# A change to a kernel

A Trainium2 kernel in raw Bass. Each change is traced through the code before it is run; then its result is given, and at the end why.

## The inputs

From the reference program:

~~~python
kernel_name = 'mk_seq_postln_d1_jaxref_r8_d1e1ea'
~~~

The reference program's inputs, by name, type and shape:

~~~text
L0_attn_x: float32 [2, 1024, 256]
L0_attn_wq_w: float32 [256, 256]
L0_attn_wq_b: float32 [256]
L0_attn_wk_w: float32 [64, 256]
L0_attn_wk_b: float32 [64]
L0_attn_wv_w: float32 [64, 256]
L0_attn_wv_b: float32 [64]
L0_attn_cp_w: float32 [256, 256]
L0_attn_cp_b: float32 [256]
L0_ffn_gate_w: float32 [16, 256]
L0_ffn_gate_b: float32 [16]
L0_ffn_w1_shared: float32 [256, 176]
L0_ffn_w2_shared: float32 [176, 256]
L0_ffn_w3_shared: float32 [256, 176]
L0_ffn_w1_routed: float32 [16, 256, 176]
L0_ffn_w2_routed: float32 [16, 176, 256]
L0_ffn_w3_routed: float32 [16, 256, 176]
~~~

## The kernel

This version passes the check below. Parts that the changes do not touch are left out, as marked.

~~~python
from contextlib import ExitStack
import concourse.bass as bass
import numpy as np
from concourse import mybir
F32 = mybir.dt.float32
F32R = mybir.dt.float32r
BF16 = mybir.dt.bfloat16
U16 = mybir.dt.uint16
U32 = mybir.dt.uint32
ALU = mybir.AluOpType
ACT = mybir.ActivationFunctionType
AX_X = mybir.AxisListType.X
P = 128
B, T, C = 2, 1024, 256
NH, G = 16, 4
NKV = NH // G
HD = C // NH
KVW = NKV * HD
KC = C // P
TT = T // P
HALF = 512
NHALF = T // HALF
TH = HALF // P
NE, HID, TOPK = 16, 176, 4
# ... lines 25 to 28 left out
EPS = 1e-5
NEG = -1e30
I32 = mybir.dt.int32
GROUPS = B * T // HALF
# ... lines 33 to 39 left out
assert NHALF * NKV == TT
NREST = 4
WLOADQ, WLOADK, WLOADS1, WLOADS2 = 2, 5, 3, 4
WARM = 9
NT = B * TT
# ... lines 45 to 53 stand in the diff
EARLY = 4
NFULL = ((GROUPS - 1) * HALF * TOPK - NE * (P - 1)) // P // 4 * 4
NPAIR = NRP + NSHP
# ... lines 57 to 69 stand in the diff
NK = len(HEADGROUPS)
def max_units(q):
# ... lines 72 to 111 left out
    after = {("wA", 0, 3): [("evac", 0)]}
# ... lines 113 to 118 left out
    after[("wU", 2)] = [("pv", NK // B - 1, len(exp_steps(1)) - 1)]
    after[("wU", 5)] = [("qload", s) for s in range(NK // 2)]
    after[("wU", 7)] = [("pv", 11, len(exp_steps(HEADGROUPS[11][1])) - 1)]
    after[("wU", 9)] = [("pv", 13, len(exp_steps(HEADGROUPS[13][1])) - 1)]
# ... lines 123 to 139 left out
    for u, _ in weight_units():
# ... lines 141 to 156 left out
STEPS_LATE = rows_steps()
LATE = [item for step in STEPS_LATE for item in step]
# ... lines 159 to 162 left out
def count(*kinds):
    return {item: n + 1 for n, item in enumerate(i for i in SEQ + LATE if i[0] in kinds)}
S_NO, T_NO = count(*S_KINDS), count(*T_KINDS)
LAST_NORM = [i for i in SEQ if i[0] == "norm"][-1]
BEFORE_LATE = {"S": sum(i[0] in S_KINDS for i in SEQ), "T": sum(i[0] in T_KINDS for i in SEQ)}
PV_NO, EVAC_NO = count("pv"), count("evac")
PROJ_NO, CP_NO, LN_NO = count("proj"), count("cp"), count("ln")
# ... lines 170 to 176 stand in the diff
BASE, TOP = 16512, 229344
CONSTS, MASKS = 15, 10
ONES_PAIR = 1.0019378662109375
QAT = (1, 2, 0)
BOUNDED = "counted on the chip from 16 experts and 80 tiles"
WORDER = [i[1:] for i in SEQ if i[0] == "wsplit"]
AORDER = [u for u in WORDER if u[0] != "wB"]
BORDER = [u for u in WORDER if u[0] == "wB"]
def attention_moe(nc, x, wq_w, wq_b, wk_w, wk_b, wv_w, wv_b, cp_w, cp_b, gate_w, gate_b,
                  w1_shared, w2_shared, w3_shared, w1_routed, w2_routed, w3_routed,
                  rot_q, rot_k, expert_of, iota_e, out):
    xs_dram = nc.dram_tensor("xs_scratch", (NX * REG, ROW), F32, kind="Internal").ap()
    y4_dram = nc.dram_tensor("y4_scratch", (FAR, C), F32, kind="Internal").ap()
    ctx = ExitStack()
    with ctx:
        def sem(name):
            return ctx.enter_context(nc.semaphore(name))
        def pb(name, shape, dt=F32, stack=ctx):
# ... lines 195 to 201 stand in the diff
            assert place[0] <= TOP, name
            return t
        ident = sb("ident", [P, P])
        ident_b = sb("ident_b", [P, P], BF16)
        mask_b = sb("mask_b", [P, P], BF16)
# ... lines 207 to 218 stand in the diff
        iota_b = sb("iota_b", [P, NE])
        regb = sb("regb", [P, NE])
        m128 = sb("m128", [P, NE])
        one16 = sb("one16", [P, NE])
        base = sb("base", [P, NE])
# ... lines 224 to 226 left out
        top = sb("top", [P, TH, 8])
        idx = sb("idx", [P, TH, 8], U32)
# ... lines 229 to 234 left out
        slotu = sb("slotu", [P, GROUPS, TH, TOPK], U32)
# ... lines 236 to 240 left out
        E_b = sb("E_b", [P, NTILE])
# ... lines 242 to 247 left out
        st1 = sb("st1", [P, 6])
        mv1 = sb("mv1", [P, 3, 2])
        ve1 = sb("ve1", [P, 3, 1])
# ... lines 251 to 257 stand in the diff
        mv2 = sb("mv2", [P, NSHP, 2, 2])
        ve2 = sb("ve2", [P, NSHP, 2])
        rs2 = sb("rs2", [P, NSHP, 2])
# ... lines 261 to 276 stand in the diff
        at_wA = place[0]
        wA = sb("wA", [P, NX, 2, C], F32R)
        weights = place[0]
        wB = sb("wB", [P, NX, C], F32R)
        wU = sb("wU", [P, NX, 2, KC, 2 * HID], F32R)
        place[0] = at_wA
        wA_raw = sb("wA_raw", [P, NX, 2, C])
# ... lines 284 to 291 stand in the diff
        assert place[0] <= weights_end
        place[0] = weights
# ... lines 294 to 315 left out
        place[0] = wU_at + 9 * slot - 2 * G * HALF * 2 - KC * 3 * T * 2
# ... lines 317 to 324 left out
        cpT = sb("cpT", [P, KC, C])
        assert place[0] <= weights_end, (place[0], weights_end)
# ... lines 327 to 333 stand in the diff
        psX = pb("psX", [P, 2, KC, P], F32, moe)
        psH = pb("psH", [P, 2, HALF], F32, moe)
        psG = pb("psG", [P, 2, 2, P], F32, moe)
        psR2 = pb("psR2", [P, HALF], F32, moe)
# ... lines 338 to 347 left out
        s_const = sem("s_const")
# ... lines 349 to 353 left out
        s_Sfree = sem("s_Sfree")
# ... lines 355 to 369 left out
        s_rs1 = sem("s_rs1")
        s_x1 = sem("s_x1")
# ... lines 372 to 379 stand in the diff
        s_pool = sem("s_pool")
        s_w = {u: sem("s_wld_" + "_".join(map(str, u))) for u in WORDER + LASTU}
# ... lines 382 to 385 left out
        s_wlob = sem("s_wlob")
# ... lines 387 to 391 left out
        s_xs = [sem(f"s_xs{i}") for i in range(NXS)]
        s_xT = sem("s_xT")
        s_xh = sem("s_xh")
        s_xl = sem("s_xl")
        s_up = sem("s_up")
        s_h1 = sem("s_h1")
        s_z = sem("s_z")
        s_tanh = sem("s_tanh")
        s_g = sem("s_g")
# ... lines 401 to 407 left out
        s_ysc = [sem(f"s_ysc{i}") for i in range(NYS)]
        s_y4a = [sem(f"s_y4a_{i}") for i in range(NSHP)]
        s_y4b = [sem(f"s_y4b_{i}") for i in range(NSHP)]
        s_sum = sem("s_sum")
        s_added = sem("s_added")
        s_shift = sem("s_shift")
        s_st2 = sem("s_st2")
        s_var2 = sem("s_var2")
        s_rstd2 = sem("s_rstd2")
# ... lines 417 to 426 stand in the diff
            return m < EARLY or m >= EARLY + NRP
        def shared_pair(m):
# ... lines 429 to 441 stand in the diff
                return [a[:, u[1]:u[2], n, :] for a, n in ((wA, 0), (wA, 1), (wA_raw, 1))]
            return [a[:, u[1], n, :, :] for a, n in ((wU, 0), (wU, 1), (wU_raw, 1))]
        def loads_of(u):
            return {"wA": 2 if u[1] == 0 else 1, "wB": 4 if u[1] == 0 else 2, "wU": 2}[u[0]]
        @block.sync
        def _(sp):
            def xload(b, half):
                t0 = b * T + half * HALF
# ... lines 450 to 549 left out
            def pads(e0):
                if e0 == 0:
                    sp.wait_ge(s_bi, 1)
                _, rows = nc.values_load_multi_w_load_instructions(
# ... lines 554 to 562 left out
            for n in range(NRP):
# ... lines 564 to 567 left out
                if 2 * n == NFULL:
                    sp.wait_ge(s_Sfree, S_NO[("list", 1)])
                    sp.wait_ge(s_scat[GROUPS - 1], 16 * TH * TOPK)
                    sp.wait_ge(s_pad, 16 * NX)
                if n % 2 == 0:
# ... lines 573 to 587 stand in the diff
            for i in range(NYS):
                sp.wait_ge(s_ysc[i], 16 * len([n for n in range(MOST) if n // 2 % NYS == i]))
            y4_rows = y4_dram.rearrange("(i p k) c -> p i (k c)", p=P, k=TOPK)
            for n in range(NSHP):
                for i, s in ((2 * n, s_y4a[n]), (2 * n + 1, s_y4b[n])):
                    sp.dma_start(y4[:, i, :, :].rearrange("p k c -> p (k c)"), y4_rows[:, i, :]).then_inc(s, 16)
# ... lines 594 to 599 left out
        def _(pool):
            chain = [0]
            def link(ins):
                chain[0] += 1
                ins.then_inc(s_pool, 1)
                pool.wait_ge(s_pool, chain[0])
            for m in (ident, ident_b, mask_b, padrow):
                nc.gpsimd.memset(m[:, :], 0.0).then_inc(s_const, 1)
            for m in (tri_b, ones_b):
                nc.gpsimd.memset(m[:, :], 1.0).then_inc(s_const, 1)
            pool.wait_ge(s_const, 6)
            for m in (ident, ident_b):
                nc.gpsimd.affine_select(out=m[:, :], in_=m[:, :], compare_op=ALU.not_equal, fill=1.0, base=0,
                                        pattern=[[-1, P]], channel_multiplier=1).then_inc(s_const, 1)
            nc.gpsimd.affine_select(out=mask_b[:, :], in_=mask_b[:, :], compare_op=ALU.is_ge, fill=NEG, base=0,
                                    pattern=[[-1, P]], channel_multiplier=1).then_inc(s_const, 1)
# ... lines 616 to 627 stand in the diff
            nc.gpsimd.iota(j128[:, :], pattern=[[0, 1]], base=0, channel_multiplier=P,
                           allow_small_or_imprecise_dtypes=True).then_inc(s_const, 1)
            nc.gpsimd.memset(KS[1][:, :, :].bitcast(F32), ONES_PAIR).then_inc(s_ones[1], 1)
            nc.gpsimd.memset(V[1][:, :, :, HD:2 * HD], 1.0).then_inc(s_ones[1], 1)
            def scatter_rows(b, q, n):
# ... lines 633 to 661 stand in the diff
                if kind == "split":
                    _, b, m, half = item
                    n = PROJ_NO[("proj", b, m, half)] - 1
                    rows = KVW if m == 0 else P
                    part = (kp if m == 0 else qp[:, m - 1, :, :])[:, :, half * HALF:(half + 1) * HALF]
                    pool.wait_ge(s_part2, n + 1)
                    nc.gpsimd.tensor_tensor(part[:, 2, :], rest[0:rows, n % NREST, :], part[:, 1, :], ALU.subtract).then_inc(s_part3, 1)
                elif kind == "norm":
# ... lines 670 to 674 left out
                    row = x1[:, tile_of(b, i), :]
                    nc.gpsimd.tensor_tensor(row, row, cpb_b[:, :], ALU.add).then_inc(s_res, 1)
                elif item in SEL_NO:
                    _, k, n, _ = item
                    pool.wait_ge(s_Tfree, T_NO[item])
                    blk = prob[:, (PV_NO[("pv", k, n)] - 1) % NPROB, :, 0:P]
                    nc.gpsimd.affine_select(out=blk, in_=blk, compare_op=ALU.is_ge, fill=0.0, base=0,
                                            pattern=[[0, G], [1, P]], channel_multiplier=-1).then_inc(s_diag, 1)
# ... lines 683 to 723 left out
            for n in range(NRP):
                send(n)
                if NSCAT + n < TH * TOPK:
                    scatter_rows(B - 1, NHALF - 1, NSCAT + n)
            def token_rows(n, t):
                i = 2 * n + t
                pool.wait_ge((s_y4a, s_y4b)[t][n], 16)
                link(nc.gpsimd.tensor_tensor(y4[:, i, 0:2, :], y4[:, i, 0:2, :], y4[:, i, 2:4, :], ALU.add))
                link(nc.gpsimd.tensor_tensor(y4[:, i, 0, :], y4[:, i, 0, :], y4[:, i, 1, :], ALU.add))
# ... lines 733 to 747 stand in the diff
                act.dma_start(bq_n[:, m:m + 1], wq_b[m * P:(m + 1) * P].rearrange("(p a) -> p a", a=1)).then_inc(s_wk, 16)
# ... lines 749 to 752 left out
            def run(item):
# ... lines 754 to 756 left out
                if kind == "st":
                    _, k, n, h = item
                    c0 = exp_steps(HEADGROUPS[k][1])[n][1]
                    step = PV_NO[("pv", k, n)] - 1
# ... lines 761 to 806 left out
                elif kind == "split":
                    _, b, m, half = item
                    n = PROJ_NO[("proj", b, m, half)] - 1
                    rows = KVW if m == 0 else P
                    part = (kp if m == 0 else qp[:, m - 1, :, :])[:, :, half * HALF:(half + 1) * HALF]
                    act.wait_ge(s_Sfree, S_NO[("proj", b, m, half)])
                    nc.scalar.copy(part[:, 1, :], rest[0:rows, n % NREST, :]).then_inc(s_part2, 1)
                elif kind == "yT":
                    act.wait_ge(s_T, T_NO[item])
                    nc.scalar.copy(yT[:, item[2] % 2, :, :], ps[:, 0:C].rearrange("p (k t) -> p k t", k=KC)).then_inc(s_Tfree, 1)
                elif kind == "ln":
# ... lines 818 to 825 stand in the diff
                    if k:
                        act.wait_ge(s_mrow, 16 * k)
                    act.wait_ge(s_T, T_NO[item])
                    nc.scalar.copy(MT[:, :], ps[0:MROWS * G * TH, :].bitcast(BF16)[:, 0:P]).then_inc(s_Tfree, 1)
                elif kind == "x1T":
                    _, b, i = item
# ... lines 832 to 839 stand in the diff
                    elif h and i % TH == 0:
# ... lines 841 to 850 stand in the diff
                    nc.scalar.activation(lg[:, :, :], lg[:, :, :], ACT.Tanh, scale=0.5).then_inc(s_th, 1)
                elif kind == "wsplit":
                    u = item[1:]
                    act.wait_ge(s_w[u], 16 * loads_of(u))
                    if u[0] == "wB":
                        if u[1]:
                            act.wait_ge(s_wlob, BORDER.index(u))
                        nc.scalar.copy(wBt[KB2:P, 0:u[2] - u[1], :], wB_raw[KB2:P, u[1]:u[2], :])
                        nc.scalar.copy(wB[0:KB2, u[1]:u[2], :], wB_raw[0:KB2, u[1]:u[2], :]).then_inc(s_whi, 1)
                    else:
                        hi, lo, raw = weight_part(u)
                        nc.scalar.copy(hi, raw).then_inc(s_whi, 1)
# ... lines 863 to 889 stand in the diff
                    act.wait_ge(s_down, m - 1)
                nc.scalar.copy(gh[:, m % 2, :, :, :], psG[:, :, :, :]).then_inc(s_gh, 1)
            def scaled(m):
                if shared(m):
                    return
                n = m - EARLY
# ... lines 896 to 899 left out
                for t, done in enumerate((s_y0, s_y1)):
                    nc.scalar.activation(ys[:, n % NYS, t, :], psY[:, t, 0:C], ACT.Identity,
                                         scale=sel[:, n % NSEL, t, 0:1]).then_inc(done, 1)
            act.wait_ge(s_pv, len(PV_NO))
            for i in range(-2, NPAIR + 2):
# ... lines 905 to 916 left out
                if 0 <= i + 1 < NPAIR:
# ... lines 918 to 920 left out
                for u in LAST_AT.get(i, ()):
# ... lines 922 to 930 stand in the diff
        @block.vector
        def _(dve):
            chain = [0]
            def link(ins):
                chain[0] += 1
                ins.then_inc(s_dve, 1)
                dve.wait_ge(s_dve, chain[0])
            nc.vector.memset(KS[0][:, :, :].bitcast(F32), ONES_PAIR).then_inc(s_ones[0], 1)
# ... lines 939 to 955 stand in the diff
                if kind in S_KINDS:
                    dve.wait_ge(s_S, S_NO[item])
                    ps = psR if item in LATE else psS[:, (S_NO[item] - 1) % 4, :]
# ... lines 959 to 968 left out
                if kind == "proj":
                    _, b, m, half = item
                    n = PROJ_NO[item] - 1
                    rows = KVW if m == 0 else P
# ... lines 973 to 1001 left out
                elif kind == "norm":
# ... lines 1003 to 1006 left out
                    if k:
                        dve.wait_ge(s_Sfree, S_NO[("norm", k - 1)])
# ... lines 1009 to 1011 left out
                    nc.vector.tensor_tensor(y[q][:, :, g * KVW:(g + 1) * KVW].rearrange("p i (h d) -> p i h d", h=G),
                                            ps[:, :, :, 0:HD], rc4.to_broadcast([P, TH, G, HD]), ALU.mult).then_inc(s_Sfree, 1)
                elif kind == "cp":
                    _, b, i = item
                    n = CP_NO[item] - 1
# ... lines 1017 to 1026 stand in the diff
                    src = ps[:, C:C + TH * NE] if item in LATE else ps[:, 0:TH * NE]
                    nc.vector.tensor_copy(lg[:, :, :], src.rearrange("p (i e) -> p i e", i=TH)).then_inc(s_Sfree, 1)
# ... lines 1029 to 1037 stand in the diff
                    for i in range(TH):
                        last = nc.vector.max(out=top[:, i, :], in_=lg[:, i, :])
                    link(last)
# ... lines 1041 to 1054 stand in the diff
                    tile_rows(True)
                elif kind == "rank":
                    _, b, q = item
                    h = b * NHALF + q
                    link(nc.vector.tensor_tensor(slotf[:, :, :], ps[:, 0:TH * NE].rearrange("p (i e) -> p i e", i=TH),
                                                 base[:, :].unsqueeze(1).to_broadcast([P, TH, NE]), ALU.add))
                    nc.vector.tensor_tensor(base[:, :], ps[:, TH * NE:TH * NE + NE], base[:, :], ALU.add).then_inc(s_Sfree, 1)
# ... lines 1062 to 1094 left out
            def tile_rows(rest_of):
# ... lines 1096 to 1108 left out
                nc.vector.tensor_copy(rep[:, 1, :], er[:, 3:4].to_broadcast([P, P])).then_inc(s_rep, 1)
# ... lines 1110 to 1114 left out
                    link(nc.vector.tensor_tensor(du[:, :], nu[:, 1:NE + 1], nu[:, 0:NE], ALU.subtract))
            for item in SEQ:
# ... lines 1117 to 1126 stand in the diff
                if m:
                    dve.wait_ge(s_g, m)
                nc.vector.tensor_tensor(z[:, :, :], h1[:, :, :], psH[:, :, HID:2 * HID], ALU.mult).then_inc(s_z, 1)
            def gated(m):
                dve.wait_ge(s_tanh, m + 1)
                dve.wait_ge(s_z, m + 1)
                if m:
# ... lines 1134 to 1142 stand in the diff
                nc.vector.tensor_tensor(gl[:, m % 2, :, :, :], psG[:, :, :, :], gh[:, m % 2, :, :, :].bitcast(F32),
# ... lines 1144 to 1163 stand in the diff
                    return
                dve.wait_ge(s_down, m + 1)
                n = shared_pair(m)
                if n == 0 or n >= EARLY:
                    for h in range(GROUPS - 1 if n == 0 else GROUPS):
                        dve.wait_ge(s_scat[h], 16 * TH * TOPK)
                for t, s in enumerate((s_y0, s_y1)):
                    row = x1[:, 2 * n + t, :]
                    nc.vector.scalar_tensor_tensor(out=row, in0=psY[:, t, 0:C], scalar=0.5, in1=row,
                                                   op0=ALU.mult, op1=ALU.add).then_inc(s, 1)
            for i in range(-2, NPAIR + 2):
# ... lines 1175 to 1178 left out
                if i + 2 < NPAIR:
                    low_rows(i + 2)
                    if not shared(i + 2):
                        if 2 * (i + 2 - EARLY) in (0, NFULL):
                            dve.wait_ge(s_Sfree, S_NO[("list", int(i + 2 > EARLY))])
# ... lines 1184 to 1188 left out
                if 0 <= i < NPAIR:
                    low_gated(i)
                for item in late(i, 1):
# ... lines 1192 to 1228 stand in the diff
            pe.wait_ge(s_const, 6)
            for n in range(WARM):
                mm(psS[:, 0, :], ones_b[:, :], ones_b[:, :].unsqueeze(1).to_broadcast([P, HALF // P, P]), start=True, stop=True)
            pe.wait_ge(s_const, MASKS)
# ... lines 1233 to 1420 left out
            pe.wait_ge(s_Sfree, BEFORE_LATE["S"])
            pe.wait_ge(s_evac, NK)
            experts = {}
# ... lines 1424 to 1438 stand in the diff
            def up(m):
                if m == 0:
                    pe.wait_ge(s_wlo, 1 + max(AORDER.index(u) for u in (("wU", 0), ("wA", 0, 3))))
                    pe.wait_ge(s_wlob, 1)
                if m == EARLY:
                    pe.wait_ge(s_wlo, len(AORDER))
                    pe.wait_ge(s_wlob, len(BORDER))
# ... lines 1446 to 1449 left out
                if not shared(m) and (m - EARLY) % 2 == 0:
                    n = m - EARLY
                    _, e = nc.values_load_multi_w_load_instructions(
# ... lines 1453 to 1456 left out
                if m:
                    pe.wait_ge(s_z, m)
                for t in tiles_of(m):
# ... lines 1460 to 1466 stand in the diff
                pe.wait_ge(s_g, m + 1)
                if m:
# ... lines 1469 to 1518 left out
    half = HD // 2
# ... lines 1520 to 1550 left out
~~~

## The check

Each version is built for the chip and then run in the instruction-level simulator with its race detector on. The run must end, and the outputs must be finite and agree with the reference within bounds. A version can fail by a data race, a semaphore race, a deadlock, NaN or inf, wrong values, a read of memory that it has not written, or a refusal by the build. The simulator fills memory that was never written with NaN and refuses most reads of bytes that still belong to an earlier tile. The race detector takes semaphore waits and drains, with what follows from them, as order. Queue order serves between TensorE's matmuls and transposes, except in the row-tile case below; on another engine it does not order a compute instruction's write after an earlier compute instruction's read, whatever the distance. It also counts as data races, when nothing orders them, two engines on one PSUM bank and 32-partition quadrant, reads included; two matmuls from different row tiles of one tiling mode into one bank and quadrant; and two Pool instructions in which different Q7 cores both read or both write the same 16 partitions, the cores being counted from each operand's start partition. A wait on an engine's compute instruction covers its earlier compute instructions. Most reads of SBUF or PSUM bytes last written under another tensor's name are refused, padding included.

## Change 1, to the kernel above

~~~diff
--- before.py
+++ after.py
@@ -45,9 +45,8 @@
 NX = NE + 1
 KA, KB, KB2 = P, HID - P, 64
 REG = B * T + P
-META = 8
-HALFROW = C + 2 * META
-ROW = HALFROW
+META = 3 * TOPK
+ROW = C + META
 NTILE = 2 * -(-(B * T * TOPK // P + NE) // 2)
 NRP = NTILE // 2
 NSHP = NT // 2
@@ -57,13 +56,17 @@
 LASTR = EARLY + NRP - 1
 MOST = (B * T * TOPK - P) // P + NE
 assert MOST == NTILE - 1
-ADDER = (("pool", "pool"), ("pe", "pe"), ("pool", "dve"), ("pe", "pool"), ("dve", "pe"), ("pool", "pe"), ("dve", "pe"), ("dve", "pe"))
+ADDER = (("pool", "pool"), ("pe", "pe"), ("dve", "pool"), ("pe", "dve"), ("pe", "pool"), ("pe", "dve"), ("pe", "pool"), ("pe", "pe"))
 SUMS = [(n, t) for n in range(NSHP) for t in range(2) if ADDER[n][t] == "pe"]
 FIRST_LATE = [s for s in SUMS if s[0] >= 2][0]
 POOLED = [(n, t) for n in range(NSHP) for t in range(2) if ADDER[n][t] == "pool"]
-POWS_AFTER = {(2, 0): (0, 1), (3, 1): (2, 3), (5, 0): (4,)}
+UNITS = [((n, 0), (n, 1)) for n in range(NSHP - 1)] + [((NSHP - 1, t),) for t in range(2)]
+POWS_AFTER = {(0, 1): (0,), (2, 1): (1, 2), (4, 1): (3, 4)}
+DVE_ORDER = [("sum", 2, 0), ("stat", 0), ("stat", 1), ("shift", 0), ("sum", 3, 1), ("shift", 1), ("stat", 2), ("stat", 3), ("shift", 2),
+             ("sum", 5, 1), ("stat", 4), ("shift", 3), ("shift", 4), ("stat", 5), ("stat", 6), ("shift", 5), ("stat", 7), ("shift", 6),
+             ("stat", 8), ("shift", 7), ("shift", 8)]
 FAR = B * T * TOPK
-NXS, NYS, NSEL = 4, 2, 6
+NXS, NYS, NSEL = 3, 2, 6
 NSCAT = 8
 PAD0 = 5
 HEADGROUPS = [(b, q, g) for b in range(B) for q in range(NHALF) for g in range(NKV)]
@@ -170,7 +173,6 @@
 SEL_NO = {item: n + 1 for n, item in enumerate(
     i for i in SEQ if i[0] == "st" and i[3] == G - 1 and exp_steps(HEADGROUPS[i[1]][1])[i[2]][2])}
 LASTCP = ("cp", B - 1, TT - 1)
-XT_NO = {m: n + 1 for n, m in enumerate(m for m in range(NPAIR) if m < EARLY or m >= EARLY + NRP)}
 UNDER = 5
 LAST_AT = {-2: LASTU[0:1], -1: LASTU[1:3], 0: LASTU[3:UNDER], 1: LASTU[UNDER:]}
 LOWS_AFTER = {1: LASTU[0:1], 2: LASTU[1:2], 3: LASTU[2:]}
@@ -195,7 +197,7 @@
             return stack.enter_context(nc.psum_tensor(name, shape, dt))
         place = [BASE]
         def sb(name, shape, dt=F32):
-            width = 2 if dt in (BF16, U16) else 4
+            width = 2 if dt is BF16 else 4
             size = -(-int(np.prod(shape[1:])) * width // 32) * 32
             t = nc.alloc_sbuf_tensor_at(name, shape, dt, offset=place[0])
             place[0] += size
@@ -207,12 +209,8 @@
         tri_b = sb("tri_b", [P, P], BF16)
         ones_b = sb("ones_b", [P, P], BF16)
         eps_pow = sb("eps_pow", [P, TH])
-        x1 = sb("x1", [P, NT, C])
-        x1p = sb("x1p", [P, TH, 2, HALFROW], U16)
+        x1row = sb("x1row", [P, NT, ROW])
         padrow = sb("padrow", [P, ROW])
-        idf = sb("idf", [P, TH, TOPK])
-        wts = sb("wts", [P, TH, TOPK])
-        dtab = sb("dtab", [P, NT, TOPK])
         cpb_b = sb("cpb_b", [P, C])
         gwT = sb("gwT", [P, KC, NE])
         gb_b = sb("gb_b", [P, NE])
@@ -251,7 +249,6 @@
         rs1 = sb("rs1", [P, 3, 1])
         sh1 = sb("sh1", [P, 3, 1])
         prs = sb("prs", [P, 2, 2, TOPK])
-        xm = sb("xm", [P, NXS, 2, 2, META])
         sel = sb("sel", [P, NSEL, 2, 2])
         dst = sb("dst", [P, NSEL, 2], U32)
         st2 = sb("st2", [P, 2, 6])
@@ -261,16 +258,15 @@
         sh2 = sb("sh2", [P, NSHP, 2])
         work = place[0]
         xh = sb("xh", [P, 2, 2, KC, P], F32R)
-        at_xl = place[0]
-        xl = sb("xl", [P, NXS, 2, KC, P], F32R)
+        xl = sb("xl", [P, 2, 2, KC, P], F32R)
         h1 = sb("h1", [P, 2, HID])
         z = sb("z", [P, 2, HID])
+        t_ = sb("t", [P, 2, HID])
         w_ = sb("w", [P, 2, 2 * P])
         gh = sb("gh", [P, 2, 2, 2, P], F32R)
         gl = sb("gl", [P, 2, 2, 2, P], F32R)
+        x1L = sb("x1L", [P, 2, KC, P])
         work_end = place[0]
-        place[0] = at_xl
-        xsT = sb("xsT", [P, NXS, 2, KC, 2 * P], U16)
         place[0] = work
         prob = sb("prob", [P, NPROB, G, HALF])
         place[0] = max(place[0], work_end)
@@ -284,8 +280,8 @@
         wB_raw = sb("wB_raw", [P, NX, C])
         wU_raw = sb("wU_raw", [P, NX, 2, KC, 2 * HID])
         weights_end = place[0]
+        xs = sb("xs", [P, NXS, 2, ROW])
         ys = sb("ys", [P, NYS, 2, C])
-        x1L = sb("x1L", [P, 2, KC, P])
         moe_end = place[0]
         place[0] = weights_end - NX * 2 * KC * 2 * HID * 4 + 2 * KC * 2 * HID * 4
         y4 = sb("y4", [P, NT, TOPK, C])
@@ -327,7 +323,9 @@
         place[0] = weights_end
         x1T = sb("x1T", [P, KC, HALF])
         wBt = sb("wBt", [P, 3, C], F32R)
-        place[0] = max(place[0], moe_end)
+        assert place[0] <= moe_end
+        place[0] = moe_end
+        r = sb("r", [P, 2, C])
         rc = sb("rc", [P, G * TH])
         moe = ExitStack()
         psR = pb("psR", [P, HALF], F32, moe)
@@ -372,8 +370,6 @@
         s_logits = sem("s_logits")
         s_th = sem("s_th")
         s_pick = sem("s_pick")
-        s_plane = sem("s_plane")
-        s_meta = sem("s_meta")
         s_slot = sem("s_slot")
         s_scat = [sem(f"s_scat{i}") for i in range(GROUPS)]
         s_dve = sem("s_dve")
@@ -417,10 +413,8 @@
         s_norm2 = sem("s_norm2")
         s_out = sem("s_out")
         block = ctx.enter_context(nc.Block())
-        x1f = x1p[:, :, :, :].rearrange("p i h c -> p (i h c)").bitcast(F32).rearrange("p (i h c) -> p i h c", i=TH, h=2)
-        xsf = xsT[:, :, :, :, :].rearrange("p n t k c -> p (n t k c)").bitcast(F32).rearrange(
-            "p (n t k c) -> p n t k c", n=NXS, t=2, k=KC)
-        xs16 = xs_dram.bitcast(U16)
+        x1 = x1row[:, :, 0:C]
+        ID, WT, DT = slice(C, C + TOPK), slice(C + TOPK, C + 2 * TOPK), slice(C + 2 * TOPK, ROW)
         def tile_of(b, i):
             return b * TT + i
         def shared(m):
@@ -429,13 +423,10 @@
             return m if m < EARLY else m - NRP
         def sum_bank(n, t):
             c = slice(0, C) if t else slice(C, 2 * C)
+            if (n, t) == (NSHP - 1, 1):
+                return psR[:, c]
             return (psR[:, c], psR2[:, c], psX[:, 1 - t, :, :].rearrange("p k t -> p (k t)"),
                     psG[:, 1 - t, :, :].rearrange("p k t -> p (k t)"), psH[:, 0, c], psH[:, 1, c], psY[:, 0, c], psY[:, 1, c])[n]
-        def planes(engine, to, row):
-            src = row.bitcast(U16).rearrange("p (c h) -> p h c", h=2)
-            if engine is nc.scalar:
-                return engine.copy(to, src)
-            return engine.tensor_copy(to, src)
         def weight_part(u):
             kind = u[0]
             if kind == "wA":
@@ -573,15 +564,11 @@
                     _, rows = nc.values_load_multi_w_load_instructions(
                         RI[0:1, 2 * n:2 * n + 4], engines=(mybir.EngineType.SP,), min_val=0, max_val=NX * REG - P,
                         skip_runtime_bounds_check_because=BOUNDED)
-                sp.wait_ge(s_up, EARLY + n - NXS + 1)
                 if n >= NXS:
+                    sp.wait_ge(s_xT, EARLY + n - NXS + 1)
                     sp.wait_ge(s_sel, n - NXS + 1)
                 for t in range(2):
-                    at = bass.ds(rows[2 * (n % 2) + t], P)
-                    sp.dma_start_transpose(xsT[:, (EARLY + n) % NXS, t, :, :],
-                                           xs16[at, :].rearrange("r (h c) -> (r h) c", h=2)[:, 0:C]).then_inc(s_xs[n % NXS], 16)
-                    sp.dma_start(xm[:, n % NXS, t, :, :],
-                                 xs_dram[at, :].rearrange("r (h c) -> r h c", h=2)[:, :, P:P + META]).then_inc(s_xs[n % NXS], 16)
+                    sp.dma_start(xs[:, n % NXS, t, :], xs_dram[bass.ds(rows[2 * (n % 2) + t], P), :]).then_inc(s_xs[n % NXS], 16)
                 if 0 <= n - PAD0 < NE // 2:
                     pads(2 * (n - PAD0))
             sp.wait_ge(s_up, EARLY + NRP)
@@ -616,12 +603,12 @@
             nc.gpsimd.affine_select(out=tri_b[:, :], in_=tri_b[:, :], compare_op=ALU.is_ge, fill=0.0, base=-1,
                                     pattern=[[1, P]], channel_multiplier=-1).then_inc(s_const, 1)
             nc.gpsimd.memset(eps_pow[:, :], -0.5).then_inc(s_const, 1)
-            nc.gpsimd.memset(padrow[:, :].rearrange("p (h c) -> p h c", h=2)[:, :, P:P + TOPK], -1.0).then_inc(s_const, 1)
+            nc.gpsimd.memset(padrow[:, ID], -1.0).then_inc(s_const, 1)
             pool.dma_start(cp_n[:, :, :], cp_w.rearrange("(m p) c -> p m c", p=P)).then_inc(s_wload2, 16)
             pool.dma_start(cpb_b[:, :], cp_b.partition_broadcast(P)).then_inc(s_wload2, 16)
             pool.dma_start(gb_b[:, :], gate_b.partition_broadcast(P)).then_inc(s_wload2, 16)
             pool.dma_start(iota_b[:, :], iota_e.partition_broadcast(P)).then_inc(s_wload2, 16)
-            nc.gpsimd.iota(dtab[:, :, :], pattern=[[P * TOPK, NT], [1, TOPK]], base=-FAR, channel_multiplier=TOPK,
+            nc.gpsimd.iota(x1row[:, :, DT], pattern=[[P * TOPK, NT], [1, TOPK]], base=-FAR, channel_multiplier=TOPK,
                            allow_small_or_imprecise_dtypes=True).then_inc(s_const, 1)
             nc.gpsimd.iota(jcol[:, :], pattern=[[0, 1]], base=0, channel_multiplier=1,
                            allow_small_or_imprecise_dtypes=True).then_inc(s_const, 1)
@@ -633,29 +620,11 @@
                 h = b * NHALF + q
                 i, k = divmod(n, TOPK)
                 if n == 0:
+                    pool.wait_ge(s_slot, h + 1)
                     pool.wait_ge(s_const, CONSTS)
-                    if h:
-                        pool.wait_ge(s_scat[h - 1], 16 * TH * TOPK)
-                    pool.wait_ge(s_pick, h + 1)
-                    for half in range(2):
-                        nc.gpsimd.tensor_copy(x1f[:, :, half, P:P + TOPK].rearrange("p i (k a) -> p i k a", a=2),
-                                              idf[:, :, 2 * half:2 * half + 2].unsqueeze(3).to_broadcast([P, TH, 2, 2]))
-                    t0 = tile_of(b, q * TH)
-                    for half in range(2):
-                        field = x1f[:, :, half, P + TOPK:P + META].rearrange("p i (k a) -> p i k a", a=2)
-                        nc.gpsimd.tensor_copy(field[:, :, :, 1], dtab[:, t0:t0 + TH, 2 * half:2 * half + 2])
-                    pool.wait_ge(s_slot, h + 1)
-                    for half in range(2):
-                        field = x1f[:, :, half, P + TOPK:P + META].rearrange("p i (k a) -> p i k a", a=2)
-                        nc.gpsimd.tensor_copy(field[:, :, :, 0], wts[:, :, 2 * half:2 * half + 2]).then_inc(s_meta, 1)
-                    pool.wait_ge(s_meta, 2 * (h + 1))
-                if k == 0:
-                    if (b, q) != (B - 1, NHALF - 1):
-                        planes(nc.gpsimd, x1p[:, i, :, 0:C], x1[:, tile_of(b, q * TH + i), :]).then_inc(s_plane, 1)
-                    pool.wait_ge(s_plane, TH * h + i + 1)
                 nc.gpsimd.indirect_dma_start(
-                    xs16, bass.IndirectOffsetOnAxis(ap=slotu[:, h, i, k:k + 1], axis=0),
-                    x1p[:, i, :, :].rearrange("p h c -> p (h c)"), None, bounds_check=NX * REG - 1,
+                    xs_dram, bass.IndirectOffsetOnAxis(ap=slotu[:, h, i, k:k + 1], axis=0),
+                    x1row[:, tile_of(b, q * TH + i), :], None, bounds_check=NX * REG - 1,
                     oob_is_err=False).then_inc(s_scat[h], 16)
             def run(item):
                 kind = item[0]
@@ -733,15 +702,17 @@
                 if n >= EARLY:
                     pool.wait_ge((s_y0, s_y1)[t], n + NRP + 1)
                 nc.gpsimd.tensor_tensor(x1[:, i, :], x1[:, i, :], y4[:, i, 0, :], ALU.add).then_inc(s_added, 1)
-            def rstd(n):
-                pool.wait_ge(s_var2, n + 1)
-                nc.gpsimd.tensor_tensor(rs2[:, n, :], ve2[:, n, :], eps_pow[:, 0:2], ALU.pow).then_inc(s_rstd2, 1)
+            def rstd(u):
+                n, t0 = UNITS[u][0]
+                c = slice(t0, t0 + len(UNITS[u]))
+                pool.wait_ge(s_var2, u + 1)
+                nc.gpsimd.tensor_tensor(rs2[:, n, c], ve2[:, n, c], eps_pow[:, 0:len(UNITS[u])], ALU.pow).then_inc(s_rstd2, 1)
             for n, t in POOLED:
                 token_rows(n, t)
                 for before in POWS_AFTER.get((n, t), ()):
                     rstd(before)
-            for n in range(5, NSHP):
-                rstd(n)
+            for u in range(5, len(UNITS)):
+                rstd(u)
         @block.scalar
         def _(act):
             for m in range(KC):
@@ -818,8 +789,7 @@
                     _, b, i = item
                     n = LN_NO[item] - 1
                     act.wait_ge(s_rstd, n + 1)
-                    row = x1[:, tile_of(b, i), :]
-                    nc.scalar.activation(row, row, ACT.Identity, scale=rs1[:, n % 3, 0:1],
+                    nc.scalar.activation(x1[:, tile_of(b, i), :], r[:, n % 2, :], ACT.Identity, scale=rs1[:, n % 3, 0:1],
                                          bias=sh1[:, n % 3, 0:1]).then_inc(s_x1, 1)
                 elif kind == "mrow":
                     k = item[1]
@@ -832,8 +802,6 @@
                     h = b * NHALF + i // TH
                     to = x1T[:, :, (i % TH) * P:(i % TH + 1) * P]
                     if item in LATE:
-                        if i % TH == 0:
-                            act.wait_ge(s_wlob, len(BORDER))
                         if i % TH >= 2:
                             act.wait_ge(s_logits, i % TH - 1)
                         to = x1L[:, i % 2, :, :]
@@ -841,10 +809,6 @@
                         act.wait_ge(s_S, S_NO[("gate",) + divmod(h - 1, NHALF)])
                     act.wait_ge(s_T, T_NO[item])
                     nc.scalar.copy(to, ps[:, 0:C].rearrange("p (k t) -> p k t", k=KC)).then_inc(s_Tfree, 1)
-                    if item in LATE:
-                        act.wait_ge(s_scat[GROUPS - 2], 16 * TH * TOPK)
-                        act.wait_ge(s_x1, LN_NO[("ln", b, i)])
-                        planes(nc.scalar, x1p[:, i % TH, :, 0:C], x1[:, tile_of(b, i), :]).then_inc(s_plane, 1)
                 elif kind == "route":
                     _, b, q = item
                     act.wait_ge(s_Sfree, S_NO[("gate", b, q)])
@@ -863,27 +827,26 @@
             for item in SEQ:
                 run(item)
             def split_rows(m):
-                if shared(m):
-                    act.wait_ge(s_xT, XT_NO[m])
-                    src = psX[:, :, :, :]
-                else:
-                    n = m - EARLY
-                    act.wait_ge(s_xs[n % NXS], 64 * (n // NXS + 1))
-                    src = xsf[:, m % NXS, :, :, :]
+                act.wait_ge(s_xT, m + 1)
                 if m >= 2:
                     act.wait_ge(s_up, m - 1)
-                nc.scalar.copy(xh[:, m % 2, :, :, :], src).then_inc(s_xh, 1)
+                nc.scalar.copy(xh[:, m % 2, :, :, :], psX[:, :, :, :]).then_inc(s_xh, 1)
             def first_hidden(m):
                 if m:
-                    act.wait_ge(s_g, m)
+                    act.wait_ge(s_z, m)
+                    act.wait_ge(s_tanh, m)
                 act.wait_ge(s_up, m + 1)
                 nc.scalar.copy(h1[:, :, :], psH[:, :, 0:HID]).then_inc(s_h1, 1)
             def tanh(m):
-                act.wait_ge(s_z, m + 1)
+                if m:
+                    act.wait_ge(s_g, m)
                 if shared(m):
                     act.wait_ge(s_h1, m + 1)
-                src = h1 if shared(m) else z
-                nc.scalar.activation(h1[:, :, :], src[:, :, :], ACT.Tanh, scale=0.5).then_inc(s_tanh, 1)
+                    src = h1
+                else:
+                    act.wait_ge(s_z, m + 1)
+                    src = z
+                nc.scalar.activation(t_[:, :, :], src[:, :, :], ACT.Tanh, scale=0.5).then_inc(s_tanh, 1)
             def split_gated(m):
                 act.wait_ge(s_gT, m + 1)
                 if m >= 2:
@@ -922,9 +885,9 @@
                     act.wait_ge(s_w[u], 32)
                     hi, lo, raw = weight_part(u)
                     nc.scalar.copy(hi, raw).then_inc(s_whi2, 1)
-            for n in range(NSHP):
-                act.wait_ge(s_shift, n + 1)
-                for t in range(2):
+            for u, unit in enumerate(UNITS):
+                act.wait_ge(s_shift, u + 1)
+                for n, t in unit:
                     row = x1[:, 2 * n + t, :]
                     nc.scalar.activation(row, sum_bank(n, t) if (n, t) in SUMS else row, ACT.Identity, scale=rs2[:, n, t:t + 1],
                                          bias=sh2[:, n, t:t + 1]).then_inc(s_norm2, 1)
@@ -939,17 +902,18 @@
             nc.vector.memset(V[0][:, :, :, HD:2 * HD], 1.0).then_inc(s_ones[0], 1)
             nc.vector.memset(one16[:, :], 1.0)
             nc.vector.memset(nu[:, :], 0.0)
-            def route_hits():
+            def route_hits(tiles):
+                idf = x1row[:, tiles, ID]
                 link(nc.vector.tensor_tensor(
                     hit[:, :, :, :], iota_b[:, :].unsqueeze(1).unsqueeze(1).to_broadcast([P, TH, TOPK, NE]),
-                    idf[:, :, :].unsqueeze(3).to_broadcast([P, TH, TOPK, NE]), ALU.is_equal))
+                    idf.unsqueeze(3).to_broadcast([P, TH, TOPK, NE]), ALU.is_equal))
                 with nc.allow_low_precision("0 or 1 and their sums below 2, exact in bf16"):
                     nc.vector.tensor_reduce(out=pick[:, :, :], in_=hit[:, :, :, :].rearrange("p i k e -> p i e k"),
                                             op=ALU.add, axis=AX_X).then_inc(s_pick, 1)
-            def route_shares():
+            def route_shares(tiles):
                 link(nc.vector.tensor_reduce(out=tsum[:, :, 0], in_=top[:, :, 0:TOPK], op=ALU.add, axis=AX_X))
                 link(nc.vector.reciprocal(trec[:, :, :], tsum[:, :, :]))
-                nc.vector.scalar_tensor_tensor(out=wts[:, :, :], in0=top[:, :, 0:TOPK], scalar=0.5,
+                nc.vector.scalar_tensor_tensor(out=x1row[:, tiles, WT], in0=top[:, :, 0:TOPK], scalar=0.5,
                                                in1=trec[:, :, :].to_broadcast([P, TH, TOPK]), op0=ALU.mult, op1=ALU.mult)
             def run(item):
                 kind = item[0]
@@ -1017,10 +981,9 @@
                     if n >= 2:
                         dve.wait_ge(s_x1, n - 1)
                     dve.wait_ge(s_res, b * TT + i + 1)
-                    row = x1[:, tile_of(b, i), :]
-                    nc.vector.tensor_tensor(row, ps[:, 0:C], row, ALU.add).then_inc(s_Sfree, 1)
+                    nc.vector.tensor_tensor(r[:, n % 2, :], ps[:, 0:C], x1[:, tile_of(b, i), :], ALU.add).then_inc(s_Sfree, 1)
                     dve.wait_ge(s_Sfree, S_NO[item])
-                    link(nc.vector.bn_stats(st1[:, :], row))
+                    link(nc.vector.bn_stats(st1[:, :], r[:, n % 2, :]))
                     link(nc.vector.bn_aggr(mv1[:, n % 3, :], st1[:, :]))
                     nc.vector.tensor_scalar(ve1[:, n % 3, :], mv1[:, n % 3, 1:2], EPS, None, ALU.add).then_inc(s_var, 1)
                 elif kind == "gate":
@@ -1029,9 +992,9 @@
                 elif kind == "route":
                     _, b, q = item
                     h = b * NHALF + q
+                    t0 = tile_of(b, q * TH)
+                    tiles = slice(t0, t0 + TH)
                     dve.wait_ge(s_th, h + 1)
-                    if h:
-                        dve.wait_ge(s_meta, 2 * h)
                     link(nc.vector.scalar_tensor_tensor(
                         out=lg[:, :, :], in0=lg[:, :, :], scalar=0.5,
                         in1=gb_b[:, :].unsqueeze(1).to_broadcast([P, TH, NE]), op0=ALU.mult, op1=ALU.add))
@@ -1041,14 +1004,14 @@
                     for i in range(TH):
                         last = nc.vector.max_index(out=idx[:, i, :], in_max=top[:, i, :], in_values=lg[:, i, :])
                     link(last)
-                    link(nc.vector.tensor_copy(idf[:, :, :], idx[:, :, 0:TOPK]))
+                    link(nc.vector.tensor_copy(x1row[:, tiles, ID], idx[:, :, 0:TOPK]))
                     if item not in LATE:
-                        route_hits()
-                        route_shares()
-                elif kind == "hits":
-                    route_hits()
-                elif kind == "shares":
-                    route_shares()
+                        route_hits(tiles)
+                        route_shares(tiles)
+                elif kind in ("hits", "shares"):
+                    _, b, q = item
+                    t0 = tile_of(b, q * TH)
+                    (route_hits if kind == "hits" else route_shares)(slice(t0, t0 + TH))
                 elif kind == "counts":
                     tile_counts(True)
                 elif kind == "tiles":
@@ -1117,10 +1080,7 @@
                 run(item)
             def low_rows(m):
                 dve.wait_ge(s_xh, m + 1)
-                if m >= NXS:
-                    dve.wait_ge(s_up, m - NXS + 1)
-                src = psX[:, :, :, :] if shared(m) else xsf[:, m % NXS, :, :, :]
-                nc.vector.tensor_tensor(xl[:, m % NXS, :, :, :], src, xh[:, m % 2, :, :, :].bitcast(F32),
+                nc.vector.tensor_tensor(xl[:, m % 2, :, :, :], psX[:, :, :, :], xh[:, m % 2, :, :, :].bitcast(F32),
                                         ALU.subtract).then_inc(s_xl, 1)
             def product(m):
                 dve.wait_ge(s_h1, m + 1)
@@ -1134,9 +1094,9 @@
                     dve.wait_ge(s_gT, m)
                 else:
                     dve.wait_ge(s_gzero, 1)
-                nc.vector.scalar_tensor_tensor(out=w_[:, :, 0:HID], in0=h1[:, :, :], scalar=1.0, in1=z[:, :, :],
+                nc.vector.scalar_tensor_tensor(out=w_[:, :, 0:HID], in0=t_[:, :, :], scalar=1.0, in1=z[:, :, :],
                                                op0=ALU.add, op1=ALU.mult)
-                nc.vector.scalar_tensor_tensor(out=w_[:, :, KA + KB2:KA + KB2 + KB], in0=h1[:, :, KA:HID], scalar=1.0,
+                nc.vector.scalar_tensor_tensor(out=w_[:, :, KA + KB2:KA + KB2 + KB], in0=t_[:, :, KA:HID], scalar=1.0,
                                                in1=z[:, :, KA:HID], op0=ALU.add, op1=ALU.mult).then_inc(s_g, 1)
             def low_gated(m):
                 dve.wait_ge(s_gh, m + 1)
@@ -1144,20 +1104,19 @@
                                         ALU.subtract).then_inc(s_gl, 1)
             def match(n):
                 j = n % NSEL
-                dve.wait_ge(s_xs[n % NXS], 64 * (n // NXS + 1))
+                dve.wait_ge(s_xs[n % NXS], 32 * (n // NXS + 1))
                 if n >= NSEL:
                     dve.wait_ge(s_y0, EARLY + n - NSEL + 1)
                     dve.wait_ge(s_y1, EARLY + n - NSEL + 1)
                     dve.wait_ge(s_ysc[n % NYS], 32 * ((n - NSEL) // NYS + 1))
                 for t in range(2):
+                    row = xs[:, n % NXS, t, :]
                     last = nc.vector.scalar_tensor_tensor(
-                        out=prs[:, t, :, :], in0=xm[:, n % NXS, t, :, 0:TOPK],
-                        scalar=E_b[:, 2 * n + t:2 * n + t + 1], in1=xm[:, n % NXS, t, :, TOPK:META],
+                        out=prs[:, t, :, :], in0=row[:, ID].unsqueeze(1).to_broadcast([P, 2, TOPK]),
+                        scalar=E_b[:, 2 * n + t:2 * n + t + 1], in1=row[:, C + TOPK:ROW].rearrange("p (a k) -> p a k", a=2),
                         op0=ALU.is_equal, op1=ALU.mult)
                 link(last)
-                link(nc.vector.tensor_reduce(out=sel[:, j, :, :],
-                                             in_=prs[:, :, :, :].rearrange("p t h (k a) -> p t a (h k)", a=2),
-                                             op=ALU.add, axis=AX_X))
+                link(nc.vector.tensor_reduce(out=sel[:, j, :, :], in_=prs[:, :, :, :], op=ALU.add, axis=AX_X))
                 nc.vector.tensor_scalar(dst[:, j, :], sel[:, j, :, 1], float(FAR), None, ALU.add).then_inc(s_sel, 1)
             def scaled(m):
                 if not shared(m):
@@ -1192,37 +1151,44 @@
                     run(item)
                 if i - 1 == LASTR:
                     scaled(LASTR)
-            def token_sums(n):
-                for t in range(2):
-                    i = 2 * n + t
-                    row = x1[:, i, :]
+            def token_rows(n, t):
+                i = 2 * n + t
+                row = x1[:, i, :]
+                dve.wait_ge((s_y4a, s_y4b)[t][n], 16)
+                link(nc.vector.tensor_tensor(y4[:, i, 0:2, :], y4[:, i, 0:2, :], y4[:, i, 2:4, :], ALU.add))
+                link(nc.vector.tensor_tensor(y4[:, i, 0, :], y4[:, i, 0, :], y4[:, i, 1, :], ALU.add))
+                link(nc.vector.tensor_tensor(row, row, y4[:, i, 0, :], ALU.add))
+            def statistics(u):
+                for n, t in UNITS[u]:
+                    row = x1[:, 2 * n + t, :]
                     if ADDER[n][t] == "pe":
-                        dve.wait_ge(s_sum, max(SUMS.index(u) for u in SUMS if u[0] == n) + 1)
+                        dve.wait_ge(s_sum, max(SUMS.index(u_) for u_ in SUMS if u_[0] == n and (n < NSHP - 1 or u_ == (n, t))) + 1)
                         row = sum_bank(n, t)
                     elif ADDER[n][t] == "pool":
                         dve.wait_ge(s_added, POOLED.index((n, t)) + 1)
-                    else:
-                        dve.wait_ge((s_y4a, s_y4b)[t][n], 16)
-                        link(nc.vector.tensor_tensor(y4[:, i, 0:2, :], y4[:, i, 0:2, :], y4[:, i, 2:4, :], ALU.add))
-                        link(nc.vector.tensor_tensor(y4[:, i, 0, :], y4[:, i, 0, :], y4[:, i, 1, :], ALU.add))
-                        link(nc.vector.tensor_tensor(row, row, y4[:, i, 0, :], ALU.add))
                     last = nc.vector.bn_stats(st2[:, t, :], row)
                 link(last)
-                for t in range(2):
+                for n, t in UNITS[u]:
                     last = nc.vector.bn_aggr(mv2[:, n, t, :], st2[:, t, :])
                 link(last)
-                nc.vector.tensor_scalar(ve2[:, n, :], mv2[:, n, :, 1], EPS, None, ALU.add).then_inc(s_var2, 1)
-            def shifts(n):
-                dve.wait_ge(s_rstd2, n + 1)
-                nc.vector.scalar_tensor_tensor(out=sh2[:, n, :], in0=mv2[:, n, :, 0], scalar=-1.0, in1=rs2[:, n, :],
+                n, t0 = UNITS[u][0]
+                c = slice(t0, t0 + len(UNITS[u]))
+                nc.vector.tensor_scalar(ve2[:, n, c], mv2[:, n, c, 1], EPS, None, ALU.add).then_inc(s_var2, 1)
+            def shifts(u):
+                n, t0 = UNITS[u][0]
+                c = slice(t0, t0 + len(UNITS[u]))
+                dve.wait_ge(s_rstd2, u + 1)
+                nc.vector.scalar_tensor_tensor(out=sh2[:, n, c], in0=mv2[:, n, c, 0], scalar=-1.0, in1=rs2[:, n, c],
                                                op0=ALU.mult, op1=ALU.mult).then_inc(s_shift, 1)
             dve.wait_ge(s_y0, NPAIR)
             dve.wait_ge(s_y1, NPAIR)
-            for n in range(NSHP):
-                token_sums(n)
-                if n:
-                    shifts(n - 1)
-            shifts(NSHP - 1)
+            for step in DVE_ORDER:
+                if step[0] == "sum":
+                    token_rows(step[1], step[2])
+                elif step[0] == "stat":
+                    statistics(step[1])
+                else:
+                    shifts(step[1])
         @block.tensor
         def _(pe):
             mm = nc.tensor.matmul
@@ -1424,15 +1390,19 @@
             def tiles_of(m):
                 return range(1 if m == LASTR else 2)
             def rows_back(m):
-                if not shared(m):
-                    return
                 if m:
                     pe.wait_ge(s_xl, m)
-                pe.wait_ge(s_x1, NT if m >= EARLY else 2 * EARLY)
-                n = shared_pair(m)
+                if shared(m):
+                    pe.wait_ge(s_x1, NT if m >= EARLY else 2 * EARLY)
+                    n = shared_pair(m)
+                    src = x1row[:, 2 * n:2 * n + 2, :]
+                else:
+                    n = m - EARLY
+                    pe.wait_ge(s_xs[n % NXS], 32 * (n // NXS + 1))
+                    src = xs[:, n % NXS, :, :]
                 for t in tiles_of(m):
                     for k in range(KC):
-                        last = nc.tensor.transpose(psX[:, t, k, :], x1[:, 2 * n + t, k * P:(k + 1) * P], ident[:, :])
+                        last = nc.tensor.transpose(psX[:, t, k, :], src[:, t, k * P:(k + 1) * P], ident[:, :])
                 last.then_inc(s_xT, 1)
             def expert(m, t):
                 return slice(0, 1) if shared(m) else bass.ds(experts[m][t], 1)
@@ -1460,7 +1430,7 @@
                     e = expert(m, t)
                     parts = [(a, k, n) for a, n in ((xh, 0), (xh, 1), (xl, 0)) for k in range(KC)]
                     for a, k, n in parts:
-                        last = mm(psH[:, t, 0:2 * HID], a[:, m % (2 if a is xh else NXS), t, k, :], wU[:, e, n, k, :],
+                        last = mm(psH[:, t, 0:2 * HID], a[:, m % 2, t, k, :], wU[:, e, n, k, :],
                                   start=((a, k, n) == parts[0]), stop=((a, k, n) == parts[-1]))
                 last.then_inc(s_up, 1)
             def gated_back(m):
~~~

### Trace

1. Hunks in order.
- META becomes 12, ROW 268; HALFROW goes.
- ADDER, UNITS, POWS_AFTER, DVE_ORDER re-plan the tail; NXS 4→3; XT_NO goes.
- `x1row` [P,NT,268] replaces x1, x1p, idf, wts, dtab; xm goes.
- Work area: xl has 2 slots, `t_` is new, x1L moves in, xsT goes.
- `xs` and ys follow weights_end; `r` follows moe_end.
- s_plane and s_meta go; x1 becomes a slice; sum_bank(7,1) is psR.
- SP loads plain rows, 32 per s_xs turn; padrow and iota use ID and DT.
- Scatter reads x1row directly.
- rstd, norm, statistics and shifts go by unit.
- Activation and Vector: ln via r, tanh into t_, splits from psX, match from xs.
- PE transposes routed rows too, and indexes xl by m % 2.

2. Space. Changed low tensors before: x1 16384, x1p 4352, padrow 1088, idf 64, wts 64, dtab 256, xm 512, together 22720. After: 17152 + 1072 = 18224, so −4496. Work: xh 4096, xl 8192, h1 and z 2816, w_ 2048, gh and gl 8192 gave 25344. Now 4096+4096+4224+2048+8192+2048 = 24704. The tail after weights_end was 7168 (x1T 4096 + wBt 3072). Now it is xs 6432 + ys 4096 + r 2048 = 12576, so +5408. With prob at three slots (24576) the net is +272; with four, +912. NPROB and some constants are left out, so the total cannot be formed. The new assert has 7168 <= 10528 and holds.

3. Does xs land on live bytes? Slots are [0,2144), [2144,4288), [4288,6432) after weights_end, over x1T and wBt. Pairs 0 to 2 carry no printed wait, but their addresses come from RI, the first list. That list counts group 2, whose route needs its gate, the last reader of x1T; group 3 goes to x1L. wBt is read by the low split, whose lines are left out. It belongs to SEQ on VectorE, whose list completion covers earlier VectorE instructions. Lines 554 to 562, which gate pair 0, are also left out, so this is a residual risk. ys overlaps wBt's last 736 bytes; `pe.wait_ge(s_wlob, len(BORDER))` at EARLY precedes the first routed output.

4. x1L now lies over prob's end. The late x1T copies run inside the pair loop, after `act.wait_ge(s_pv, len(PV_NO))`. The removed s_wlob wait protected only x1L's former place over wBt.

5. xs ring. n=0,1,2 fill slots 0,1,2. n=3 waits s_xT >= EARLY+1 and s_sel >= 1. PE has then transposed pair 0 (m=EARLY), and match(0) has run to its s_sel increment. At n=20, s_xT >= EARLY+18 and s_sel >= 18 cover n=17 in slot 2. Last, n=39 waits EARLY+37 and 37 and covers n=36. Two DMAs give 32 per turn, matching `32 * (n // NXS + 1)`. Both waiters have passed before the semaphore is raised again, so no mixed count exists. The Trainium skill's DMA page calls for a semaphore per in-flight slot; this has one, and waits for the full count.

6. Can PE now block for ever in rows_back? The load for m=EARLY needs list 0; VectorE itself demands list 0 at i=2 before that pair's match. NFULL is (6144−2032)//128//4*4 = 32, so the second barrier is n=16, m=20. Group 3's last scatters follow send(7), i.e. m=11, well before. XT increments once per m, so split_rows' `s_xT, m + 1` agrees.

7. psX is one bank. PE writes after s_xl >= m, Activation reads after s_xT, VectorE reads after s_xh. No two engines overlap. For xl slot m%2, split_rows waits s_up >= m−1, so up(m−2) is done, and low_rows waits s_xh. LASTR transposes one tile; the other half keeps defined old values.

8. Hidden stage. first_hidden(m) waits s_z and s_tanh >= m, covering product's and tanh's reads of h1. tanh(m) waits s_g >= m before overwriting t_. product(m) overwrites z after s_g m; gated(m−1) had waited for tanh, so Activation's read of z is finished too. RAW edges: shared by s_h1, routed by s_z, gated by s_tanh and s_z.

9. r. cp(n) waits s_x1 >= n−1, so ln(n−2) has read the slot. `dve.wait_ge(s_Sfree, S_NO[item])` precedes bn_stats. Activation's write of x1 follows s_rstd, which follows VectorE's s_var and therefore its x1 read.

10. Scatter source. ID, WT and x1 must be in place before the DMA. s_slot follows rank, which follows pick and gate, which follow the transposes of finished x1. WT precedes the slot increment in route; for the late group the order is left out. DT is covered by CONSTS. Later overwrites by scaled wait s_scat: groups 0–2 at n=0, all four at n>=EARLY. Tiles 0–7 lie in groups 0 and 1. Each group owns its tiles, so losing s_meta frees nothing early.

11. match. row[:, ID] becomes [P,2,4]; in1 is the 8 columns from C+4 as a=2: WT then DT. prs[:, t] is [P,2,4], and the reduce gives [P,2,2], weight at 0, destination at 1. Before prs is rewritten its reader was linked. The late `_, b, q = item` unpack relies on tuples whose making is left out.

12. Tail order. SUMS are (1,0),(1,1),(3,0),(4,0),(5,0),(6,0),(6,1),(7,0),(7,1). Banks: psR2, psG, psH0, psH1, psY0, psY1, psR. Would (7,1) in psR meet (0,1)? Pair 0 is pooled, so psR is unused. Pair 6 shares psY0, and its statistic waits for both sums; unit 7 waits only (7,0), and PE then writes psR, another bank. The PSUM page's bank and quadrant rule is kept.

13. Deadlock in the tail. Pool: (0,0),(0,1), rstd0 needs stat0, which needs added 2: met. (2,1), rstd1 needs stat1 (PE sums); VectorE goes shift0, sum(3,1), shift1, stat2 (added 3: met), releasing rstd2. (4,1) then rstd3 needs stat3, rstd4 needs stat4 (added 4: met). Units 5 to 8: stat5, stat6, shift5, stat7, shift6, stat8, shift7, shift8; each shift follows its own stat. VectorE sums (2,0),(3,1),(5,1) precede stats 2, 3, 5. The st2 reuse follows link(last). s_norm2 still rises 16 times in tile order.

14. Weighing. No printed line gives a fault. The residual risks are the small byte growth, the left-out guards for xs over wBt, and the left-out late item order. The riskiest new access is the xs ring refill, closed by `sp.wait_ge(s_xT, EARLY + n - NXS + 1)` with the s_sel wait. The forecast is a pass.

Verdict before the run: it passes the check (chance of passing: 82 in 100).

### Result

The version passed the check. It also gave the right result on a Trainium2 chip.

## Why change 1 passed

A near version failed with a data race:

~~~text
PsumBankConflict: PSUM bank conflict (core 0): DVE READ(psR2) and the earlier PE WRITE(psR2) both use PSUM bank 5, partitions 0-31, and nothing orders them: the earlier instruction is PE instruction #3213 and engine DVE is only synchronized with PE instructions through #3208.
Prior Instruction I-14888 :  PE Matmult out=[dt.float32@psR2_set:[[512, 128], [1, 256]]] in=[dt.float32@y4_120_set+3840:[[16384, 128], [1, 256]], dt.float32@ident_49_set:[[128, 128], [1, 128]]] start_tensor_calc=False stop_tensor_calc=True tile_size=(128, 128) tile_position=(0, 0)  update:S[s_sum]++1
[cut]
~~~

From that version to this one:

~~~diff
--- before.py
+++ after.py
@@ -424,4 +424,6 @@
         def sum_bank(n, t):
             c = slice(0, C) if t else slice(C, 2 * C)
+            if (n, t) == (NSHP - 1, 1):
+                return psR[:, c]
             return (psR[:, c], psR2[:, c], psX[:, 1 - t, :, :].rearrange("p k t -> p (k t)"),
                     psG[:, 1 - t, :, :].rearrange("p k t -> p (k t)"), psH[:, 0, c], psH[:, 1, c], psY[:, 0, c], psY[:, 1, c])[n]
@@ -1161,5 +1163,5 @@
                     row = x1[:, 2 * n + t, :]
                     if ADDER[n][t] == "pe":
-                        dve.wait_ge(s_sum, SUMS.index((n, t)) + 1)
+                        dve.wait_ge(s_sum, max(SUMS.index(u_) for u_ in SUMS if u_[0] == n and (n < NSHP - 1 or u_ == (n, t))) + 1)
                         row = sum_bank(n, t)
                     elif ADDER[n][t] == "pool":
~~~

The easiest place to break is the planned tail, where PE adds rows in PSUM while VectorE takes statistics. `ADDER` gives pair 1 to PE twice, and `sum_bank` puts (1,0) and (1,1) in the two halves of psR2, one bank. The printed wait takes `max(SUMS.index(u_) ...)` over the pair, so VectorE waits for s_sum 2 before it reads either half.

The near version waited for `SUMS.index((n, t)) + 1`, which is 1 for (1,0). Its message names a PE write to psR2 from y4 offset 3840. With 1024 elements per tile that is tile 3, k=3, the last addend of (1,1). The DVE read is likely the statistic of (1,0), since the message does not print that instruction.

Pair 7 is split into two units, and unit 7 waits for (7,0) alone, s_sum 7. That is sound because `return psR[:, c]` moves (7,1) out of psY's second bank, where (7,0) lies. What the near version would do at pair 7 was not run.

The deciding rule is in the check and the message: two engines on one bank and quadrant need an order, even at disjoint columns. The PSUM page of the Trainium skill states the same hazard.

The trace in hindsight. The forecast was right. Step 12 decided it, with the right rule and the right reason for (7,1), but it never tested pair 1, the pair that the near version broke.

False in step 12: "(6,0),(6,1)" in SUMS. `ADDER[6]` is ("pe", "pool"), so SUMS has eight entries, and "its statistic waits for both sums" is false of pair 6: it waits for s_sum 6 and s_added 5. Step 13 therefore omits Pool's (6,1), which follows rstd4 and precedes rstd5; the order still closes.

False in step 2: "18224, so −4496". padrow's 1072 bytes round up to 1088, giving 18240 and −4480, and nets of +288 or +928.

Steps 2, 3, 10 and 11 leaned on left-out lines; the pass settles their doubts for the simulator.

To carry over. When PSUM sums are reassigned among engines or statistics are split into smaller units, list for each bank every sum that it holds, and check that the reader's wait covers the last PE write to that bank, not only to its own columns, or that PE waits for the reader before each write that the reader's wait does not cover.
